# A change to a kernel

A Trainium2 kernel in raw Bass. Each change is traced through the code before it is run; then its result is given, and at the end why.

## The inputs

The reference program's inputs, by name, type and shape:

~~~text
x: float32 [32, 128, 2048]
itok_B_1_7: int32 [32]
itok_B_1_14: int32 [32]
L0_cond_weight: float32 [2048, 2048]
L0_cond_bias: float32 [2048]
L0_cond_lora_a_weights: float32 [8, 16, 2048]
L0_cond_lora_b_weights: float32 [8, 2048, 16]
L0_cond_scaling_factors: float32 [8]
L1_cond_weight: float32 [16, 2048, 2048]
~~~

## The kernel

This version passes the check below. Parts that the changes do not touch are left out, as marked.

~~~python
from contextlib import ExitStack
import concourse.bass as bass
from concourse import mybir
F32 = mybir.dt.float32
F32R = mybir.dt.float32r
I32 = mybir.dt.int32
ALU = mybir.AluOpType
P = 128
NB = 32
T = 16
HT = 8
G = 4
NG = 2
NQ = 8
NA = 8
RANK = 16
NW = 16
C1 = 4
PART = (1, 0, 3, 2)
NU = 8
K = 7
NRAW = 8
NS = 6
NOST = 4
IDS = 5 * NB + 3
STEP = 2048.0
WARM = 12
MM = 0.2267
STEP_US = 48 * MM
LEAD = 13.0
X_ROLE = {"b11": (0, 0), "b12": (0, 1), "b21": (1, 0), "b22": (1, 1)}
W_ROLE = {"a11": (0, 0), "a12": (0, 1), "a21": (1, 0), "a22": (1, 1)}
X_PLAIN = (("x", 0, 0), ("x", 1, 0), ("x", 0, 0), ("t", 0), ("x", 1, 1), ("x", 1, 1), ("t", 1))
X_ADDED = {2: (0, 1), 3: (1, 1), 4: (0, 1), 6: (1, 0)}
X_SAVED = {2: 0, 3: 1}
W_PLAIN = (("w", 0, 0), ("w", 0, 1), ("s", 0), ("s", 1), ("s", 2), ("s", 3), ("w", 1, 1))
UNIT = (1, 0, -1, 0, 1, 0, 1)
SLOT = ({"X": 0, "Y": 1, "Q": 2, "Z": 1}, {"X": 2, "Y": 1, "Q": 0, "Z": 1})
TARGET = ("X", "Y", "Q", "X", "X", "Z", "X")
HOME = {"Y": (0, 0), "Z": (0, 1), "X": (1, 0), "Q": (1, 1)}
MADE_OF = ((1, 0), (1, 1), (0, 0))
MADE = (("m1", 1, 0), ("m2", 0, 2), ("m3", 2, 1))
MADE_FROM = 10.0
MADE_EVERY = 12.5
LATE = (("m4", 1, 3),)
LATE_FROM = 2
class Eight:
    t = ("b11", "b21", "b11", "b21", "b12", "b22", "b12", "b22")
    w = ("a11", "a12", "a21", "a22", "a11", "a12", "a21", "a22")
    blk = (None, 0, None, 2, None, 1, None, 3)
    new_t = (0, 1, 4, 5)
    fresh = (0, 2, 4, 6)
    turn = (0, 2, 4, 6)
    first = (1, 3, 5, 7)
    last = {0: 1, 2: 3, 1: 5, 3: 7}
    x_need = ("b11", "b21", "b12", "b22")
    x_done = (("b11", 0), ("b21", 1), ("b12", 4), ("b22", 5))
    w_need = ("a11", "a12", "a21", "a22")
    w_done = (("a11", 4), ("a12", 5), ("a21", 6), ("a22", 7))
class Seven:
    t = ("b11", "b21", "b11", "b11", "b12", "b22", "b21")
    w = ("a11", "a12", "a11", "a21", "a11", "a12", "a22")
    blk = (0, 0, 1, 3, 3, 1, 2)
    new_t = (0, 1, 2, 3, 4, 5, 6)
# ... lines 65 to 69 left out
    x_done = (("b11", 3), ("b12", 4), ("b22", 5), ("b21", 6))
    w_need = ("a21", "a22", "a11", "a12")
    w_done = (("a21", 3), ("a11", 4), ("a12", 5), ("a22", 6))
PLAIN = (0,)
FORM = [Eight if q in PLAIN else Seven for q in range(NG * K)]
STEPS = [(q, i) for q in range(NG * K) for i in range(len(FORM[q].t))]
NSTEP = len(STEPS)
BEGIN = [STEPS.index((q, 0)) for q in range(NG * K)]
TILES = [(role, h) for role in FORM[2].w_need for h in range(2)]
def last_step(q, blk):
    return BEGIN[q] + FORM[q].last[blk]
def evicts(s):
    q, i = STEPS[s]
    return FORM[q].blk[i] is not None
# ... lines 84 to 90 left out
        before = [u for u in range(s) if sets[u] == side]
# ... lines 92 to 107 left out
SETS, X_SLOT, X_STEP, PRIOR_EV, PRIOR_X = place_steps()
def place_tiles(needs, dones):
    slots, freed = [dict(zip(needs[0], range(4)))], [{}]
    for q in range(1, NG * K):
        was = dones[q - 1]
        slots.append({role: slots[-1][old] for role, (old, _) in zip(needs[q], was)})
        freed.append({role: (old, BEGIN[q - 1] + i) for role, (old, i) in zip(needs[q], was)})
    return slots, freed
XS, X_FREED = place_tiles([f.x_need for f in FORM], [f.x_done for f in FORM])
WS, W_FREED = place_tiles([f.w_need for f in FORM], [f.w_done for f in FORM])
# ... lines 118 to 126 left out
    late = {0: {(1, 1): [8, 9], (1, 2): [10], (2, 0): [11], (2, 1): [12], (3, 0): [13], (3, 1): [14], (4, 0): [15]},
            2: {(1, 2): [8], (2, 2): [9], (3, 2): [10], (4, 1): [11], (4, 2): [12], (5, 2): [13], (6, 2): [14],
                (7, 2): [15]}}
# ... lines 130 to 145 left out
def cost_of(b):
    if b[0] == "S":
        return (12 if b[4] == 0 else 6) * MM
    return {"W": 12 * MM, "LA": 2.1, "LB": 0.24}[b[0]]
def program(nc, xt, x1, a0, w0, w1, bt, bias, ids, scal, eye, out):
# ... lines 151 to 157 left out
    end1 = te[at["W", NSTEP - 1, 3]]
    def t_of(s):
        if s < 0:
            return s * STEP_US
        return ts[at["W", s, 0]] if s < NSTEP else end1 + (s - NSTEP) * STEP_US
    def ev_key(s, ot):
        return te[at["W", s, ot if s == NSTEP - 1 else 3]] + 0.4 + 0.1 * ot
    def made_key(p):
        return MADE_FROM + MADE_EVERY * p
    def late_key(p):
        return t_of(BEGIN[2] + LATE_FROM + p) + 5.0
    def s_slot(b):
        return (3 * b[3] + b[4]) % NS
    def yadd_key(q, ot):
        key = te[at["LB", q, ot]] + 0.3
        if q == 0 and ot >= HT:
            key = max(key, end1 + (7.4 if ot < 12 else 17.0) + 0.2 * ot)
        return key
    def first_free(n):
        if n < 4:
            return max(s for s in range(NSTEP) if X_SLOT[s] == n // 2)
        return max(w for w in range(2 * NSTEP) if w % 3 == n - 4) // 2
    splits = []
    for s, (q, i) in enumerate(STEPS):
        for h in range(2):
            key = t_of(s) + (24 * h - 48) * MM + (3.2 if FORM[q] is Seven and (i, h) == (4, 0) else 0.25)
            splits.append((key - (6.0 if s == 0 else 0.0), "W", (s, h)))
        if X_STEP[s] == s:
            for c in range(2):
                splits.append((t_of(s - 1) + 0.2 + 1.6 * c - (6.0 if s == 0 else 0.0), "T", (s, c)))
    weights = [b for b in blocks if b[0] == "S"]
    for n, b in enumerate(weights):
# ... lines 190 to 197 left out
    for q in range(NQ):
        for b in range(G):
            for half in range(2):
                if q == 0 and half == 0:
                    key = te[at["LB", 0, 7]] + 3.2 + 1.2 * b
                elif q == 0:
                    for part in range(2):
                        key = yadd_key(0, 11 + 4 * part) + 1.0 + 1.0 * b
                        splits.append((key, "Y", (0, 1, b, part)))
                    continue
                else:
                    key = te[at["S", q - 1, C1 - 1, 7 if half else 3, 2]] + (1.0 if half else 0.5) + 4.0 * b
                splits.append((key, "Y", (q, half, b, 2)))
        for half in range(2):
            for pair in range(2):
                if q == 0:
                    key = t_of(NSTEP - 2) + 3.0 + pair if half == 0 else te[at["LB", 0, 7]] + 0.3 + 8.3 * pair
                elif half == 0:
                    key = ts[at["S", q - 1, 1, 0, 0]] - 10.0 + 4.0 * pair
# ... lines 217 to 222 left out
    def lo_key(*what):
        return split_key[what] + 1.2
    loads = []
    for q in range(NG * K):
        n = q % K
        for role in X_ROLE:
            for c in range(2):
                if q == 0:
                    key = -30.0 + {"b11": 1.5, "b21": 6.0, "b12": 16.0, "b22": 18.0}[role] + 1.2 * c
                else:
                    key = lo_key("T", X_FREED[q][role][1], c) + 1.5
                loads.append((key, "x", (q, role, c)))
                if n in X_SAVED:
                    loads.append((key + 22.0, "xsave", (q, role, c)))
        for role in W_ROLE:
            for h in range(2):
                if q == 0:
                    key = -30.0 + {"a11": 1.0, "a12": 4.0, "a21": 10.0, "a22": 13.0}[role] + 1.2 * h
                else:
                    key = lo_key("W", W_FREED[q][role][1], h) + 1.5
                loads.append((key, "w", (q, role, h)))
    for p in range(8):
        for i in range(len(MADE_OF)):
            loads.append((made_key(p) - 12.0 + 0.1 * i, "made", (p, i)))
        for n, (_, i, _) in enumerate(MADE):
            loads.append((made_key(p) + 3.0 + 3.0 * n, "keep", (p, i)))
        for i in range(2):
            loads.append((late_key(p) - 12.0 + 0.1 * i, "late", (p, i)))
        for n, (_, i, _) in enumerate(LATE):
            loads.append((late_key(p) + 3.0 + 3.0 * n, "later", (p, i)))
    tile_no = [None] * NRAW
    free_at = []
    for role in ("a21", "a11", "a12", "a22"):
        for h in range(2):
            step = BEGIN[-1] + dict(FORM[-1].w_done)[role]
            free_at.append((WS[NG * K - 1][role] * 2 + h, lo_key("W", step, h) + 1.0, ("W", step, h)))
    free_at = {k: (key, what) for k, key, what in free_at}
    raw_user = {k: what for k, (_, what) in free_at.items()}
    free_at = {k: key for k, (key, _) in free_at.items()}
    raw_of, raw_prior, raw_fill, fills = {}, {}, {}, [0] * NRAW
    for key, kind, index in splits:
        if kind not in ("S", "BS"):
            continue
        what = (kind, *index)
        k = min(free_at, key=lambda i: free_at[i])
        raw_of[what], raw_prior[what] = k, raw_user[k]
        fills[k] += 32 if kind == "BS" else 16
        raw_fill[what] = fills[k]
        loads.append((free_at[k], "raw", what))
        raw_user[k], free_at[k] = what, key + 1.5
    adds, sums = [], []
    for q in range(NG * K):
        n, s0 = q % K, BEGIN[q]
        for role in ("a11", "a22"):
            for h in range(2):
                if UNIT[n]:
                    if q == 0:
                        key = {"a11": -28.0, "a22": 0.0}[role] + 4.0 * h
                    else:
                        key = lo_key("W", W_FREED[q][role][1], h) + 11.0
                    adds.append((key, "unit", (q, role, h)))
        if n in X_ADDED:
            for role in X_ROLE:
                for c in range(2):
                    adds.append((lo_key("T", X_FREED[q][role][1], c) + 10.5, "acc", (q, role, c)))
        if FORM[q] is Eight:
            continue
        for h in range(2):
            adds.append((t_of(s0 - 2 + h) + 0.3, "s1", (q, h)))
            adds.append((t_of(s0 + h) + 0.3, "s2", (q, h)))
            adds.append((t_of(s0 + 2) + 0.3 + 2.5 * h, "s4", (q, h)))
            adds.append((t_of(s0 + 3) + 0.3 + 2.5 * h, "s3", (q, h)))
        for c in range(2):
            sums.append((t_of(s0 - 1) + 6.0 + 0.1 * c, "t3", (q, c)))
            sums.append((t_of(s0 - 1) + 8.3 if c == 0 else t_of(s0) + 6.5, "t2", (q, c)))
            sums.append((t_of(s0) + 8.0 + 0.1 * c, "t4", (q, c)))
            sums.append((t_of(s0 + 1) + 8.0 + 0.1 * c, "t1", (q, c)))
    for g in range(NG):
        q3 = K * g + 3
        z_at = {0: (q3, 3), 1: (q3 + 1, 2), 3: (q3 + 1, 3), 2: (q3 + 1, 4)}
        if FORM[q3] is Eight:
            z_at = {0: (q3, 4), 2: (q3, 6), 1: (q3, 7), 3: (q3 + 1, 2)}
        w_at = {0: (q3 + 2, 2), 2: (q3 + 2, 3), 3: (q3 + 2, 4), 1: (q3 + 3, 2)}
        for blk in range(4):
            for oh in range(2):
                for name, (q, i) in (("z", z_at[blk]), ("w", w_at[blk])):
                    sums.append((t_of(BEGIN[q] + i) + 8.3 + 0.1 * oh, name, (g, blk, oh)))
    for p in range(8):
        for n, (kind, _, _) in enumerate(MADE):
            adds.append((made_key(p) + 3.0 * n, kind, (p,)))
        for n, (kind, _, _) in enumerate(LATE):
            adds.append((late_key(p) + 3.0 * n, kind, (p,)))
    for key, kind, index in splits:
        if kind == "S" and index[2] // 2 == PART[index[1]]:
            adds.append((key - 1.0, "eye", index))
    adds.sort(key=lambda t: (t[0], t[1], t[2]))
    pool_no, count = {}, 0
    for _, kind, index in adds:
        if kind not in ("acc", "more"):
            count += 1
            pool_no[(kind, *index)] = count
    sums.sort()
    sum_no = {(kind, *index): i + 1 for i, (_, kind, index) in enumerate(sums)}
    fast, slow = [], []
    for s, (q, i) in enumerate(STEPS):
        if evicts(s):
            for ot in range(4):
                (fast if q % K in (0, 2) and i in FORM[q].first else slow).append((ev_key(s, ot), s, ot))
# ... lines 331 to 334 left out
    def out_no(q, kc, b):
        return (q * C1 + kc) * G + b
    for g in range(NG):
        for name, n in (("Y", 1), ("Z", 5), ("X", 6), ("Q", 4)):
            for blk in range(4):
# ... lines 340 to 342 left out
                if name == "Z":
                    key = t_of(BEGIN[K * g + 6]) + (3.0 + 5.0 * blk if g == 0 else 1.5 * (0, 2, 3, 1)[blk] - 7.0)
                loads.append((key, "store", (g, name, blk)))
    la_key = ev_key(last_step(NG * K - 2, 2), 3) + 6.0
    for q in range(NQ):
        if q == 0:
            loads += [(la_key + kh, "la", (0, kh)) for kh in range(2)]
            for b in range(G):
                loads.append((la_key + 2.0, "xs", (0, 0, b)))
                loads.append((t_of(BEGIN[-1]) - 3.0, "xs", (0, 1, b)))
                loads.append((t_of(BEGIN[-1] + 3) + 5.0, "y", (0, 0, 2, b)))
                loads.append((ev_key(NSTEP - 2, 3) + 7.0, "y", (0, 1, 0, b)))
                loads.append((ev_key(NSTEP - 1, 3) + 3.0, "y", (0, 1, 1, b)))
        else:
            begin = ts[at["S", q - 1, 0, 0, 0]]
            first = te[at["LA", q - 1, 0]] + 45.0 if q > 1 else te[at["LA", 0, 0]] + 6.0
            second = te[at["LA", q - 1, 1]] + 30.0 if q > 1 else te[at["LA", 0, 1]] + 6.0
            loads.append((first, "la", (q, 0)))
            loads.append((second, "la", (q, 1)))
            for b in range(G):
                if q > 1:
                    loads.append((ts[at["S", q - 2, 2, 0, 0]] + 2.0 + 10.0 * b, "xs", (q, 0, b)))
                    loads.append((te[at["LA", q, 0]] + 0.5 + 5.0 * b, "xs", (q, 1, b)))
                    loads.append((lo_key("Y", q - 1, 0, b, 2) + 1.0 + 4.0 * b, "y", (q, 0, 2, b)))
                else:
                    loads.append((second + 2.0, "xs", (q, 0, b)))
                    loads.append((te[at["LA", q, 0]] + 0.5, "xs", (q, 1, b)))
                    loads.append((begin + 24.0 + 3.0 * b, "y", (q, 0, 2, b)))
                loads.append((begin + 46.0 + 9.0 * b, "y", (q, 1, 2, b)))
        for kc in range(C1):
            for b in range(G):
                end = te[at["S", q, kc, NU - 1, max(0, b - 1)]]
                loads.append((end + 3.0, "out", (q, kc, b)))
    loads.append((1.0, "const", ()))
    loads.sort(key=lambda t: (t[0], t[1], t[2]))
    with ExitStack() as ctx:
        def sem(name):
            return ctx.enter_context(nc.semaphore(name))
        def sb(name, shape, dt=F32, where=ctx):
            return where.enter_context(nc.sbuf_tensor(name, shape, dt))
# ... lines 383 to 390 left out
        with ExitStack() as one:
            acc = sb("acc", [P, 3, 4, 2048], where=one)
            xb = sb("xb", [P, 4, 2, 1024], where=one)
            wb = sb("wb", [P, 4, 2, 1024], where=one)
# ... lines 395 to 405 left out
        raw = wb[:].rearrange("p a b n -> p (a b) n")
        first = acc[:, 1, 1, :]
        wide = first[0:NB, 0:P]
        ids_i = first[0:NB, 128:128 + IDS].bitcast(I32)
# ... lines 410 to 415 left out
        near = first[0:NB, 640:704].rearrange("p (s n) -> p s n", s=2)
        base, pair, key_t = (first[0:NB, c:c + NB + 1] for c in (704, 740, 776))
        below, put, ones = (first[0:NB, c:c + NB] for c in (812, 844, 876))
        rank, odd_i = first[0:NB, 908:909], first[0:NB, 912:912 + NB + 1].bitcast(I32)
        pick = acc[:, 1, 2, 0:NB * NA].rearrange("p (b a) -> p b a", a=NA)
        bank = [ctx.enter_context(nc.psum_tensor(f"acc{i}", [P, 512], F32)) for i in range(8)]
        spare = 4 * (1 - SETS[0])
        acca, order_at = bank[spare + 3], bank[spare + 2]
        s_ids = sem("s_ids")
        s_eye = sem("s_eye")
        s_const = sem("s_const")
        s_ones = sem("s_ones")
        s_key = sem("s_key")
        s_count = sem("s_count")
        s_put = sem("s_put")
        s_order = sem("s_order")
        s_mask = sem("s_mask")
        s_xb = [[sem(f"s_xb{i}_{c}") for c in range(2)] for i in range(4)]
        s_xa = [[sem(f"s_xa{i}_{c}") for c in range(2)] for i in range(4)]
        s_xv = [[sem(f"s_xv{i}_{c}") for c in range(2)] for i in range(4)]
        s_wb = [[sem(f"s_wb{i}_{c}") for c in range(2)] for i in range(4)]
        s_ml = [[sem(f"s_ml{i}_{c}") for c in range(3)] for i in range(2)]
        s_mv = [[sem(f"s_mv{i}_{c}") for c in range(3)] for i in range(2)]
        s_dl = [[sem(f"s_dl{i}_{c}") for c in range(2)] for i in range(2)]
        s_dv = [[sem(f"s_dv{i}_{c}") for c in range(2)] for i in range(2)]
        s_y0 = [[sem(f"s_y0_{i}_{c}") for c in range(4)] for i in range(3)]
        s_pool = sem("s_pool")
        s_sum = sem("s_sum")
        s_hi = sem("s_hi")
        s_lo = sem("s_lo")
        s_mm = sem("s_mm")
        s_copy = sem("s_copy")
        s_ev = sem("s_ev")
        s_raw = [sem(f"s_raw{i}") for i in range(NRAW)]
        s_la = [sem(f"s_la{j}") for j in range(2)]
        s_xs = [sem(f"s_xs{j}") for j in range(2)]
        s_ys = [sem(f"s_ys{j}") for j in range(3)]
        s_low = sem("s_low")
        s_ya = sem("s_ya")
        s_ev1 = sem("s_ev1")
        s_out = [sem(f"s_out{i}") for i in range(NOST)]
        w_sums = nc.dram_tensor("w_sums", (4, 2, 2, 2, P, 1024), F32).ap()
        x_sums = nc.dram_tensor("x_sums", (NG, 2, 2, 2, 2, P, 1024), F32).ap()
        y0 = nc.dram_tensor("y0", (NB, 2, P, 1024), F32).ap()
# ... lines 460 to 470 left out
        def x_tile(q, role, c):
            return xb[:, XS[q][role], c, :]
        def w_tile(q, role, h):
            return wb[:, WS[q][role], h, :]
        def x_ready(eng, q, role, c):
            if (q, role) in added_no:
                eng.wait_ge(s_xa[XS[q][role]][c], added_no[q, role])
            else:
                eng.wait_ge(s_xb[XS[q][role]][c], 16 * (q + 1))
        def x_saved(eng, q, role, c):
            if (q, role) in saved_no:
                eng.wait_ge(s_xv[XS[q][role]][c], saved_no[q, role])
        def w_loaded(eng, q, role, h):
            eng.wait_ge(s_wb[WS[q][role]][h], 16 * (q + 1))
        def w_ready(eng, q, role, h):
            if ("unit", q, role, h) in pool_no:
                eng.wait_ge(s_pool, pool_no["unit", q, role, h])
            else:
                w_loaded(eng, q, role, h)
        def ev_done(eng, s, ot):
            eng.wait_ge(s_copy if (s, ot) in by_copy else s_ev, ev_no[s, ot])
        def blk_view(slot, blk):
            return acc[:, slot, blk, :].rearrange("p (b m) -> p b m", b=G)
        def tile_view(slot, blk, ot):
            return blk_view(slot, blk)[:, :, P * ot:P * ot + P]
        def made_tile(p, i):
            c = (4 * (p % 2) + i) * 1024
            return acc[:, 2].rearrange("p k n -> p (k n)")[:, c:c + 1024]
        def late_tile(p, i):
            return acc[:, 1, 1 + p % 2, 1024 * i:1024 * i + 1024]
        def late_blk(p, i):
            return 1 + p % 2
        def late_loaded(eng, p, i):
            eng.wait_ge(s_dl[p % 2][i], 16 * (p // 2 + 1))
        def late_kept(eng, p, i):
            eng.wait_ge(s_dv[p % 2][i], 16 * (p // 2 + 1))
        def sum_stored(eng, what, role, h):
            p = TILES.index((role, h))
            for _, i, n in MADE:
                if n == what:
                    made_kept(eng, p, i)
            for _, i, n in LATE:
                if n == what:
                    late_kept(eng, p, i)
        def made_loaded(eng, p, i):
            eng.wait_ge(s_ml[p % 2][i], 16 * (p // 2 + 1))
        def made_kept(eng, p, i):
            eng.wait_ge(s_mv[p % 2][i], 16 * (p // 2 + 1))
        def bank_at(s, ot):
            return bank[4 * SETS[s] + ot]
        def by_batch(t):
            return t[:].rearrange("p (b n) -> p b n", b=G)
        def lb_bank(q, ot):
            if ot < 8:
                return ot % 4
            return 4 + (ot % 4 if q else ot % 3)
        def la_bank(q):
            return bank[7] if q else bank[3]
        def acca_of(q, b):
            return la_bank(q)[32 * b:32 * b + 32, P * b:P * b + P]
        def s_bank(kc, b):
            return bank[4 * (kc % 2) + b]
        def x_half(q, kh, b):
            return ystage[:, 1, b, :] if (q, kh) == (0, 1) else xst[:, b, :]
        def load_order(eng, what, q):
            top = (NB, NW, NA, 2)[what]
            lo, hi = (G * q, G * q + G) if what < 3 else (q, q + 1)
            _, values = nc.values_load_multi_w_load_instructions(
                order_i[0:1, what, lo:hi], engines=[eng.engine], min_val=0, max_val=top - 1)
            return values
        def load_flags(eng, what, top):
            _, values = nc.values_load_multi_w_load_instructions(
                order_i[0:1, what, 0:NQ], engines=[eng.engine], min_val=0, max_val=top)
            return values
# ... lines 545 to 564 left out
        for n, (key, kind, index) in enumerate(splits):
# ... lines 566 to 571 left out
        for key, kind, index in sums:
# ... lines 573 to 586 left out
        for n, (_, what, _, index) in enumerate(vector_tasks):
# ... lines 588 to 597 left out
        def _(eng):
            registers = {}
            def order(what, q):
                if (what, q) not in registers:
                    registers.pop((what, q - 3), None)
                    registers[what, q] = load_order(eng, what, q)
                return registers[what, q]
# ... lines 605 to 621 left out
            def save_x(q, role, c):
                k, j = X_ROLE[role]
                x_ready(eng, q, role, c)
                eng.dma_start(x_sums[q // K, X_SAVED[q % K], k, j, c], x_tile(q, role, c))\
                    .then_inc(s_xv[XS[q][role]][c], 16)
            def load_w(q, role, h):
                n = q % K
                if q:
                    eng.wait_ge(s_lo, number["W", W_FREED[q][role][1], h] + 1)
                o, k = W_ROLE[role]
                what = W_PLAIN[n]
                if what[0] == "w":
                    src = w0[2 * what[1] + o, 2 * what[2] + k, h]
                else:
                    if q < K:
                        sum_stored(eng, what[1], role, h)
                    src = w_sums[what[1], o, k, h]
                eng.dma_start(w_tile(q, role, h), src).then_inc(s_wb[WS[q][role]][h], 16)
            def load_made(p, i):
                role, h = TILES[p]
                o, k = W_ROLE[role]
                if p >= 2:
                    eng.wait_ge(s_pool, pool_no[MADE[-1][0], p - 2])
                    if i in [tile for _, tile, _ in MADE]:
                        made_kept(eng, p - 2, i)
                big_o, big_k = MADE_OF[i]
                eng.dma_start(made_tile(p, i), w0[2 * big_o + o, 2 * big_k + k, h]).then_inc(s_ml[p % 2][i], 16)
            def keep_made(p, i):
                role, h = TILES[p]
                o, k = W_ROLE[role]
                for kind, tile, n in MADE:
                    if tile == i:
                        eng.wait_ge(s_pool, pool_no[kind, p])
                        eng.dma_start(w_sums[n, o, k, h], made_tile(p, i)).then_inc(s_mv[p % 2][i], 16)
            def load_late(p, i):
                role, h = TILES[p]
                o, k = W_ROLE[role]
                if p < 2:
                    eng.wait_ge(s_y0[1][late_blk(p, i)], 16)
                else:
                    eng.wait_ge(s_pool, pool_no[LATE[-1][0], p - 2])
                    if i in [tile for _, tile, _ in LATE]:
                        late_kept(eng, p - 2, i)
                if i == 0:
                    sum_stored(eng, 1, role, h)
                    src = w_sums[1, o, k, h]
                else:
                    big_o, big_k = ((0, 1), (0, 0), (1, 0))[i - 1]
                    src = w0[2 * big_o + o, 2 * big_k + k, h]
                eng.dma_start(late_tile(p, i), src).then_inc(s_dl[p % 2][i], 16)
            def keep_late(p, i):
                role, h = TILES[p]
                o, k = W_ROLE[role]
                for kind, tile, n in LATE:
                    if tile == i:
                        eng.wait_ge(s_pool, pool_no[kind, p])
                        eng.dma_start(w_sums[n, o, k, h], late_tile(p, i)).then_inc(s_dv[p % 2][i], 16)
            def store_y0(g, name, blk):
                slot, (big_o, big_j) = SLOT[g][name], HOME[name]
                o, j = blk // 2, blk % 2
                if name == "Q":
                    for oh in range(2):
                        eng.wait_ge(s_sum, sum_no["w", g, blk, oh])
                else:
                    s = last_step(K * g + {"Y": 1, "Z": 5, "X": 6}[name], blk)
                    for ot in range(4):
                        ev_done(eng, s, ot)
                b0 = 16 * g + 4 * (2 * big_j + j)
                dst = y0[b0:b0 + G, big_o, :, 512 * o:512 * o + 512].rearrange("b p n -> p b n")
                eng.dma_start(dst, blk_view(slot, blk)).then_inc(s_y0[slot][blk], 16)
            def y0_stored(slot, blks=range(4)):
                for blk in blks:
                    eng.wait_ge(s_y0[slot][blk], 64 if slot == 1 else 32)
# ... lines 695 to 711 left out
            for key, kind, index in loads:
# ... lines 713 to 715 left out
                if kind == "x":
                    if index[:2] != (0, "b11"):
                        load_x(*index)
                elif kind == "xsave":
                    save_x(*index)
                elif kind == "w":
                    load_w(*index)
                elif kind == "made":
                    load_made(*index)
                elif kind == "keep":
                    keep_made(*index)
                elif kind == "late":
                    load_late(*index)
                elif kind == "later":
                    keep_late(*index)
                elif kind == "store":
                    store_y0(*index)
                elif kind == "raw":
                    load_raw(index)
                elif kind == "la":
                    q, kh = index
                    if q == 0:
                        y0_stored(1)
                    else:
                        eng.wait_ge(s_mm, at["LA", q - 1, kh] + 1)
                    for b in range(G):
                        src = a0[bass.ds(order(2, q)[b], 1), b % 2, kh].rearrange("a p n -> (a p) n")
                        eng.dma_start(la_s[:, kh, b, :], src).then_inc(s_la[kh], 16)
                elif kind == "xs":
                    q, kh, b = index
                    if (q, kh, b) == (0, 1, 0):
# ... lines 747 to 781 left out
        def _(eng):
            eng.memset(tiny[:, 0:1], 0.0).then_inc(s_ones, 1)
            eng.memset(ones, 1.0).then_inc(s_ones, 1)
            eng.wait_ge(s_eye, 16)
            def beside(eng, s):
                if s in before_ev:
                    eng.wait_ge(*before_ev[s])
                eng.wait_ge(s_mm, at["W", s, 3] + 1)
            for key, kind, index in adds:
                if kind == "acc":
                    q, role, c = index
                    k, j = X_ROLE[role]
                    big_k, big_j = X_ADDED[q % K]
                    eng.wait_ge(s_xb[XS[q][role]][c], 16 * (q + 1))
                    eng.dma_start(x_tile(q, role, c), x1[q // K, 2 * big_k + k, 2 * big_j + j, c],
                                  accum_op=ALU.add).then_inc(s_xa[XS[q][role]][c], 16)
                    continue
                if kind == "unit":
                    q, role, h = index
                    w_loaded(eng, q, role, h)
                    v = w_tile(q, role, h).rearrange("p (s n) -> p s n", s=2)[:, :, 256 * h:256 * h + P]
                    ins = eng.tensor_tensor(v, v, eye_s[:], ALU.add if UNIT[q % K] > 0 else ALU.subtract)
                elif kind == "s1":
                    q, h = index
                    beside(eng, BEGIN[q] - 3 + h)
                    w_loaded(eng, q, "a21", h)
                    w_ready(eng, q, "a22", h)
                    a21, a22 = w_tile(q, "a21", h), w_tile(q, "a22", h)
                    ins = eng.tensor_tensor(a21, a21, a22, ALU.add)
                elif kind == "s2":
                    q, h = index
                    beside(eng, BEGIN[q] - 1 + h)
                    eng.wait_ge(s_lo, number["W", BEGIN[q], h] + 1)
                    eng.wait_ge(s_pool, pool_no["s1", q, h])
                    s1, a11 = w_tile(q, "a21", h), w_tile(q, "a11", h)
                    ins = eng.tensor_tensor(a11, s1, a11, ALU.subtract)
                elif kind == "s4":
                    q, h = index
                    beside(eng, BEGIN[q] + 1)
                    eng.wait_ge(s_lo, number["W", BEGIN[q] + 1, h] + 1)
                    eng.wait_ge(s_pool, pool_no["s2", q, h])
                    s2, a12 = w_tile(q, "a11", h), w_tile(q, "a12", h)
                    ins = eng.tensor_tensor(a12, a12, s2, ALU.subtract)
                elif kind == "s3":
                    q, h = index
                    beside(eng, BEGIN[q] + 2)
                    eng.wait_ge(s_lo, number["W", BEGIN[q] + 2, h] + 1)
                    eng.wait_ge(s_pool, pool_no["s4", q, h])
                    s2, a22 = w_tile(q, "a11", h), w_tile(q, "a22", h)
                    ins = eng.tensor_tensor(s2, a22, s2, ALU.subtract)
                elif kind == "m1":
                    p, = index
                    a21, a22 = made_tile(p, 0), made_tile(p, 1)
                    made_loaded(eng, p, 0)
                    made_loaded(eng, p, 1)
                    ins = eng.tensor_tensor(a22, a21, a22, ALU.subtract)
                elif kind == "m2":
                    p, = index
                    a21, a11 = made_tile(p, 0), made_tile(p, 2)
                    made_loaded(eng, p, 2)
                    eng.wait_ge(s_pool, pool_no["m1", p])
                    ins = eng.tensor_tensor(a21, a11, a21, ALU.add)
                elif kind == "m3":
                    p, = index
                    a22, a11 = made_tile(p, 1), made_tile(p, 2)
                    made_loaded(eng, p, 2)
                    eng.wait_ge(s_pool, pool_no["m2", p])
                    ins = eng.tensor_tensor(a11, a11, a22, ALU.add)
                elif kind == "m4":
                    p, = index
                    s1, a12 = late_tile(p, 0), late_tile(p, 1)
                    late_loaded(eng, p, 0)
                    late_loaded(eng, p, 1)
                    ins = eng.tensor_tensor(a12, s1, a12, ALU.subtract)
                else:
                    q, kc, u, j = index
                    what = ("S", q, kc, u, j)
                    eng.wait_ge(s_raw[raw_of[what]], raw_fill[what])
                    t, c = raw[:, raw_of[what], :], 2 * u % 4
                    for s2 in range(2):
                        v = t[:, 512 * s2 + P * (c + s2):512 * s2 + P * (c + s2) + P]
                        ins = eng.tensor_tensor(v, v, eye_s[:, 0], ALU.add)
                ins.then_inc(s_pool, 1)
        @block.scalar
        def _(eng):
# ... lines 867 to 870 left out
            for key, what, n, index in scalar_tasks:
                if what == "ev1":
# ... lines 873 to 876 left out
                    eng.copy(ost[:, n % NOST, :], s_bank(kc, b)[:]).then_inc(s_ev1, 1)
                    continue
                if what == "ev":
                    s, ot = index
# ... lines 881 to 885 left out
                    elif k == 2:
                        for p in (6, 7):
                            eng.wait_ge(s_pool, pool_no[MADE[-1][0], p])
                            for _, tile, _ in MADE:
                                made_kept(eng, p, tile)
                    eng.wait_ge(s_mm, at["W", s, ot] + 1)
                    eng.copy(tile_view(slot, blk, ot), by_batch(bank_at(s, ot))).then_inc(s_copy, 1)
                    continue
                kind = splits[n][1]
                if kind == "W":
# ... lines 896 to 899 left out
                    else:
                        eng.wait_ge(s_pool, pool_no[("s2", "s1", "s3", "s4")[i - 2], q, h])
                    tile = 2 * s + h - 3
                    if tile >= 0:
# ... lines 904 to 939 left out
                else:
                    q, kc, u, j = index
                    what = ("S", q, kc, u, j)
                    if ("eye", q, kc, u, j) in pool_no:
                        eng.wait_ge(s_pool, pool_no["eye", q, kc, u, j])
                    else:
                        eng.wait_ge(s_raw[raw_of[what]], raw_fill[what])
# ... lines 947 to 954 left out
        def _(eng):
# ... lines 956 to 960 left out
            eng.scalar_tensor_tensor(out=base, in0=row_f, scalar=float(NB), in1=index_row,
                                     op0=ALU.mult, op1=ALU.add).then_inc(s_key, 1)
            eng.wait_ge(s_count, 1)
            before, after = (acca[0:NB, c:c + NB + 1] for c in (0, NB + 1))
# ... lines 965 to 968 left out
            eng.scalar_tensor_tensor(out=pair, in0=odd_i, scalar=STEP, in1=after,
                                     op0=ALU.mult, op1=ALU.add).then_inc(s_key, 1)
            eng.wait_ge(s_key, 6)
            eng.scalar_tensor_tensor(out=key_t, in0=pair, scalar=STEP, in1=base,
                                     op0=ALU.min, op1=ALU.subtract).then_inc(s_key, 1)
            eng.wait_ge(s_key, 7)
            eng.tensor_scalar(below, key_t[:, 0:NB], key_t[:, NB:NB + 1], 0.0, ALU.is_gt, ALU.add, accum_out=rank)\
                .then_inc(s_key, 1)
            eng.wait_ge(s_key, 8)
            eng.tensor_scalar(put, places, rank[:, 0:1], None, ALU.is_equal).then_inc(s_key, 1)
            eng.tensor_copy(wide, id7_col.to_broadcast([NB, P])).then_inc(s_key, 1)
            for key, what, n, index in vector_tasks:
                if what == "order":
# ... lines 982 to 989 left out
                    eng.tensor_tensor(order_i[:, 3, 0:NQ], quads[:, :, 2], quads[:, :, 3], ALU.not_equal)\
                        .then_inc(s_order, 1)
                    continue
                if what == "mask":
                    eng.wait_ge(s_const, 32)
# ... lines 995 to 1000 left out
                    eng.wait_ge(s_mask, 2)
                    eng.tensor_reduce(mask[:], pick, mybir.AxisListType.X, ALU.add).then_inc(s_mask, 1)
                    eng.wait_ge(s_mask, 3)
                    continue
                if what in ("t1", "t2", "t3", "t4"):
                    q, c = index
# ... lines 1007 to 1012 left out
                    elif what == "t2":
                        eng.wait_ge(s_lo, number["T", BEGIN[q], c] + 1)
                        eng.wait_ge(s_sum, sum_no["t3", q, c])
                        x_saved(eng, q, "b11", c)
                        ins = eng.tensor_tensor(b11, b11, b12, ALU.add)
                    elif what == "t4":
                        eng.wait_ge(s_lo, number["T", BEGIN[q] + 1, c] + 1)
                        eng.wait_ge(s_sum, sum_no["t2", q, c])
                        x_saved(eng, q, "b21", c)
                        ins = eng.tensor_tensor(b21, b21, b11, ALU.subtract)
                    else:
                        eng.wait_ge(s_lo, number["T", BEGIN[q] + 2, c] + 1)
                        eng.wait_ge(s_sum, sum_no["t4", q, c])
                        ins = eng.tensor_tensor(b11, b22, b11, ALU.subtract)
                    ins.then_inc(s_sum, 1)
                    continue
                if what in ("z", "w"):
                    g, blk, oh = index
                    cols = slice(256 * oh, 256 * oh + 256)
                    x, q, z = (blk_view(SLOT[g][name], blk)[:, :, cols] for name in ("X", "Q", "Z"))
                    s = last_step(K * g + (3 if what == "z" else 4), blk)
                    ev_done(eng, s, 2 * oh + 1)
                    if what == "z":
                        for ot in (2 * oh, 2 * oh + 1):
                            ev_done(eng, last_step(K * g + 2, blk), ot)
                        eng.wait_ge(s_y0[1][blk], 16 * (2 * g + 1))
                        if g == 0:
                            for p in (6, 7):
                                for _, tile, _ in LATE:
                                    if late_blk(p, tile) == blk:
                                        late_kept(eng, p, tile)
                                if any(late_blk(p, i) == blk for i in range(2)):
                                    eng.wait_ge(s_pool, pool_no[LATE[-1][0], p])
                        eng.tensor_tensor(z, x, q, ALU.add).then_inc(s_sum, 1)
                    else:
                        eng.wait_ge(s_sum, sum_no["z", g, blk, oh])
                        eng.tensor_tensor(q, x, q, ALU.add).then_inc(s_sum, 1)
                    continue
                if what == "low":
                    q, = index
                    eng.wait_ge(s_mm, at["LA", q, 1] + 1)
                    if q:
                        eng.wait_ge(s_mm, at["LB", q - 1, T - 1] + 1)
# ... lines 1056 to 1067 left out
                    ins.then_inc(s_low, 1)
                    continue
                if what == "yadd":
                    q, ot = index
# ... lines 1072 to 1078 left out
                    eng.scalar_tensor_tensor(out=v, in0=by_batch(bank[lb_bank(q, ot)]), scalar=bias_s[:, ot:ot + 1],
                                             in1=v, op0=ALU.add, op1=ALU.add).then_inc(s_ya, 1)
                    continue
                if what == "ev":
                    s, ot = index
# ... lines 1084 to 1101 left out
                    else:
                        ev_done(eng, BEGIN[q] + {1: 0, 4: 3, 5: 2}[i], ot)
                    eng.wait_ge(s_mm, at["W", s, ot] + 1)
                    got = by_batch(bank_at(s, ot))
# ... lines 1106 to 1110 left out
                    else:
                        ins = eng.tensor_tensor(dst, src, got, ALU.subtract if k in (3, 5) else ALU.add)
                    ins.then_inc(s_ev, 1)
                    continue
# ... lines 1115 to 1254 left out
def kernel(x, itok_B_1_7, itok_B_1_14, L0_cond_weight, L0_cond_bias, L0_cond_lora_a_weights,
# ... lines 1256 to 1271 left out
    arrays = {
# ... lines 1273 to 1280 left out
        "ids": c(np.hstack([np.tile(id14, (NB, 1)), id14[:, None], np.tile(at, (NB, 1)), at[:, None],
                            np.asarray(itok_B_1_7)[:, None], at[:, None] < at, STEP * (at[:, None] > at),
                            np.tile(places, (NB, 1))]).astype(np.int32)),
        "scal": c(np.broadcast_to(np.concatenate([np.asarray(L0_cond_scaling_factors), np.arange(NA)])
                                  .astype(np.float32), (P, 2 * NA))),
        "eye": np.tile(np.eye(P, dtype=np.float32), (1, 2)),
    }
    nc = bacc.Bacc("TRN2", target_bir_lowering=False, num_devices=1, dynamic_dma_scratch_size=1024)
    aps = {name: nc.dram_tensor(name, a.shape, mybir.dt.from_np(a.dtype), kind="ExternalInput").ap()
           for name, a in arrays.items()}
    o = nc.dram_tensor("out", (NB, P, T * P), F32, kind="ExternalOutput").ap()
# ... lines 1292 to 1295 left out
~~~

## The check

Each version is built for the chip and then run in the instruction-level simulator with its race detector on. The run must end, and the outputs must be finite and agree with the reference within bounds. A version can fail by a data race, a semaphore race, a deadlock, NaN or inf, wrong values, a read of memory that it has not written, or a refusal by the build. The simulator fills memory that was never written with NaN and refuses most reads of bytes that still belong to an earlier tile.

## Change 1, to the kernel above

~~~diff
--- before.py
+++ after.py
@@ -39,11 +39,12 @@
 TARGET = ("X", "Y", "Q", "X", "X", "Z", "X")
 HOME = {"Y": (0, 0), "Z": (0, 1), "X": (1, 0), "Q": (1, 1)}
 MADE_OF = ((1, 0), (1, 1), (0, 0))
-MADE = (("m1", 1, 0), ("m2", 0, 2), ("m3", 2, 1))
+MADE = (("m1", 1, 0), ("m3", 2, 1))
 MADE_FROM = 10.0
-MADE_EVERY = 12.5
+MADE_EVERY = 11.5
 LATE = (("m4", 1, 3),)
 LATE_FROM = 2
+LATE_LEAD = 10.0
 class Eight:
     t = ("b11", "b21", "b11", "b21", "b12", "b22", "b12", "b22")
     w = ("a11", "a12", "a21", "a22", "a11", "a12", "a21", "a22")
@@ -247,9 +248,10 @@
         for n, (_, i, _) in enumerate(MADE):
             loads.append((made_key(p) + 3.0 + 3.0 * n, "keep", (p, i)))
         for i in range(2):
-            loads.append((late_key(p) - 12.0 + 0.1 * i, "late", (p, i)))
+            loads.append((late_key(p) - LATE_LEAD + 0.1 * i, "late", (p, i)))
         for n, (_, i, _) in enumerate(LATE):
             loads.append((late_key(p) + 3.0 + 3.0 * n, "later", (p, i)))
+        loads.append((t_of(BEGIN[2] + 1) + 5.0 * p, "base", (p,)))
     tile_no = [None] * NRAW
     free_at = []
     for role in ("a21", "a11", "a12", "a22"):
@@ -312,6 +314,7 @@
             adds.append((made_key(p) + 3.0 * n, kind, (p,)))
         for n, (kind, _, _) in enumerate(LATE):
             adds.append((late_key(p) + 3.0 * n, kind, (p,)))
+        adds.append((t_of(BEGIN[2] + 4) + 7.0 + 10.0 * p, "more", (p,)))
     for key, kind, index in splits:
         if kind == "S" and index[2] // 2 == PART[index[1]]:
             adds.append((key - 1.0, "eye", index))
@@ -436,8 +439,10 @@
         s_wb = [[sem(f"s_wb{i}_{c}") for c in range(2)] for i in range(4)]
         s_ml = [[sem(f"s_ml{i}_{c}") for c in range(3)] for i in range(2)]
         s_mv = [[sem(f"s_mv{i}_{c}") for c in range(3)] for i in range(2)]
-        s_dl = [[sem(f"s_dl{i}_{c}") for c in range(2)] for i in range(2)]
-        s_dv = [[sem(f"s_dv{i}_{c}") for c in range(2)] for i in range(2)]
+        s_dl = [[sem(f"s_dl{i}_{c}") for c in range(2)] for i in range(3)]
+        s_dv = [[sem(f"s_dv{i}_{c}") for c in range(2)] for i in range(3)]
+        s_base = sem("s_base")
+        s_more = [sem(f"s_more{i}") for i in range(8)]
         s_y0 = [[sem(f"s_y0_{i}_{c}") for c in range(4)] for i in range(3)]
         s_pool = sem("s_pool")
         s_sum = sem("s_sum")
@@ -497,13 +502,13 @@
             c = (4 * (p % 2) + i) * 1024
             return acc[:, 2].rearrange("p k n -> p (k n)")[:, c:c + 1024]
         def late_tile(p, i):
-            return acc[:, 1, 1 + p % 2, 1024 * i:1024 * i + 1024]
+            return acc[:, 1, 1 + p % 3, 1024 * i:1024 * i + 1024]
         def late_blk(p, i):
-            return 1 + p % 2
+            return 1 + p % 3
         def late_loaded(eng, p, i):
-            eng.wait_ge(s_dl[p % 2][i], 16 * (p // 2 + 1))
+            eng.wait_ge(s_dl[p % 3][i], 16 * (p // 3 + 1))
         def late_kept(eng, p, i):
-            eng.wait_ge(s_dv[p % 2][i], 16 * (p // 2 + 1))
+            eng.wait_ge(s_dv[p % 3][i], 16 * (p // 3 + 1))
         def sum_stored(eng, what, role, h):
             p = TILES.index((role, h))
             for _, i, n in MADE:
@@ -512,6 +517,8 @@
             for _, i, n in LATE:
                 if n == what:
                     late_kept(eng, p, i)
+            if what == 2:
+                eng.wait_ge(s_more[p], 16)
         def made_loaded(eng, p, i):
             eng.wait_ge(s_ml[p % 2][i], 16 * (p // 2 + 1))
         def made_kept(eng, p, i):
@@ -656,12 +663,12 @@
             def load_late(p, i):
                 role, h = TILES[p]
                 o, k = W_ROLE[role]
-                if p < 2:
+                if p < 3:
                     eng.wait_ge(s_y0[1][late_blk(p, i)], 16)
                 else:
-                    eng.wait_ge(s_pool, pool_no[LATE[-1][0], p - 2])
+                    eng.wait_ge(s_pool, pool_no[LATE[-1][0], p - 3])
                     if i in [tile for _, tile, _ in LATE]:
-                        late_kept(eng, p - 2, i)
+                        late_kept(eng, p - 3, i)
                 if i == 0:
                     sum_stored(eng, 1, role, h)
                     src = w_sums[1, o, k, h]
@@ -676,6 +683,10 @@
                     if tile == i:
                         eng.wait_ge(s_pool, pool_no[kind, p])
                         eng.dma_start(w_sums[n, o, k, h], late_tile(p, i)).then_inc(s_dv[p % 2][i], 16)
+            def base_sum(p):
+                role, h = TILES[p]
+                o, k = W_ROLE[role]
+                eng.dma_start(w_sums[2, o, k, h], w0[o, k, h]).then_inc(s_base, 16)
             def store_y0(g, name, blk):
                 slot, (big_o, big_j) = SLOT[g][name], HOME[name]
                 o, j = blk // 2, blk % 2
@@ -728,6 +739,8 @@
                     load_late(*index)
                 elif kind == "later":
                     keep_late(*index)
+                elif kind == "base":
+                    base_sum(*index)
                 elif kind == "store":
                     store_y0(*index)
                 elif kind == "raw":
@@ -796,6 +809,14 @@
                     eng.dma_start(x_tile(q, role, c), x1[q // K, 2 * big_k + k, 2 * big_j + j, c],
                                   accum_op=ALU.add).then_inc(s_xa[XS[q][role]][c], 16)
                     continue
+                if kind == "more":
+                    p, = index
+                    role, h = TILES[p]
+                    o, k = W_ROLE[role]
+                    eng.wait_ge(s_base, 128)
+                    eng.dma_start(w_sums[2, o, k, h], w0[2 + o, k, h], accum_op=ALU.add,
+                                  max_dma_last_dim=4096).then_inc(s_more[p], 16)
+                    continue
                 if kind == "unit":
                     q, role, h = index
                     w_loaded(eng, q, role, h)
@@ -835,17 +856,11 @@
                     made_loaded(eng, p, 0)
                     made_loaded(eng, p, 1)
                     ins = eng.tensor_tensor(a22, a21, a22, ALU.subtract)
-                elif kind == "m2":
-                    p, = index
-                    a21, a11 = made_tile(p, 0), made_tile(p, 2)
-                    made_loaded(eng, p, 2)
-                    eng.wait_ge(s_pool, pool_no["m1", p])
-                    ins = eng.tensor_tensor(a21, a11, a21, ALU.add)
                 elif kind == "m3":
                     p, = index
                     a22, a11 = made_tile(p, 1), made_tile(p, 2)
                     made_loaded(eng, p, 2)
-                    eng.wait_ge(s_pool, pool_no["m2", p])
+                    eng.wait_ge(s_pool, pool_no["m1", p])
                     ins = eng.tensor_tensor(a11, a11, a22, ALU.add)
                 elif kind == "m4":
                     p, = index
@@ -1037,7 +1052,7 @@
                             ev_done(eng, last_step(K * g + 2, blk), ot)
                         eng.wait_ge(s_y0[1][blk], 16 * (2 * g + 1))
                         if g == 0:
-                            for p in (6, 7):
+                            for p in (5, 6, 7):
                                 for _, tile, _ in LATE:
                                     if late_blk(p, tile) == blk:
                                         late_kept(eng, p, tile)
~~~

### Trace

1. The diff, hunk by hunk:
   - Constants: `m2` leaves `MADE`, `MADE_EVERY` goes from 12.5 to 11.5, and `LATE_LEAD = 10.0` is new.
   - Loads: the late loads come 10 us ahead instead of 12, and eight "base" entries are new.
   - Adds: eight "more" entries are new.
   - Semaphores: `s_dl` and `s_dv` grow from 2 to 3 rows, and `s_base` and `s_more[8]` are new.
   - Helpers: `late_tile`, `late_blk`, `late_loaded` and `late_kept` use `p % 3`, so `acc[:, 1, 1..3]` is used. `sum_stored` waits on `s_more[p]` for sum 2.
   - `load_late`: threshold `p < 3`, reuse distance 3.
   - `base_sum`: a DRAM to DRAM copy into `w_sums[2]`, with its dispatch.
   - "more" on gpsimd: an accumulating DMA into `w_sums[2]`.
   - `m2` branch gone, and `m3` waits for `m1`.
   - z task: waits cover p = 5, 6, 7.

2. Does anything still need `m2`? Previously `m2` stored a11 + a21 as sum 2 from made tile 0. `m3` reads tiles 1 and 2 only, and its wait is now `pool_no["m1", p]`. `load_made(p, 0)` for p >= 2 waits on `pool_no["m3", p - 2]`. The `m3` instruction waits for `m1`, and `m1` is the last reader of tile 0. `keep_made(p, 0)` is no longer scheduled, and the waits on it vanish with the `MADE` loops. This removal is consistent.

3. Is `w_sums[2]` ordered? The eight base copies raise `s_base` to 8 * 16 = 128, and every "more" waits for 128, the full total, so all copies have landed. The accumulate is issued from gpsimd, which the Trainium skill's DMA page requires for per-element accumulate. Each p has its own region and its own `s_more[p]`. `sum_stored(2)` waits for 16. The value is w0[o,k] + w0[2+o,k], that is a11 + a21, which matches `m2`. Whether the builder takes `max_dma_last_dim` is not printed. Ordering here closes.

4. Semaphore count: two 3x2 arrays add 4, `s_base` adds 1 and `s_more` adds 8, so 13 more on about 102 listed. That stays below the 256 on the core, of which some are reserved.

5. Do the late producers match their waits? The waits are now
   `eng.wait_ge(s_dl[p % 3][i], 16 * (p // 3 + 1))` and `eng.wait_ge(s_dv[p % 3][i], 16 * (p // 3 + 1))`.
   The load at the end of `load_late` lies between two hunks and is unaltered:
   `eng.dma_start(late_tile(p, i), src).then_inc(s_dl[p % 2][i], 16)`.
   The store in `keep_late` appears in a hunk as context, also unaltered:
   `.then_inc(s_dv[p % 2][i], 16)`.
   So the increments reach rows 0 and 1 only, while the waits use rows 0, 1 and 2.

6. First trips by hand.
   - p = 0: both loads raise `s_dl[0][0]` and `s_dl[0][1]` to 16. `m4` waits for row 0 >= 16 and passes.
   - p = 1: the loads raise row 1 to 16. `m4` waits for row 1 >= 16 and passes.
   - p = 2: the loads go into `acc[:, 1, 3]` and raise row 0 from 16 to 32. `m4` calls `late_loaded(eng, 2, 0)`, which is `s_dl[2][0] >= 16`.
   - p = 5: its loads would raise row 1, and its wait would be `s_dl[2][0] >= 32`.
   - p = 7: its loads would raise row 1, and its wait would be `s_dl[1][0] >= 48`.
   No printed line increments `s_dl[2]`, so its value stays 0.

7. Could the reused row 0 be reported as a semaphore race before that? The p = 2 load increments `s_dl[0]` while the p = 0 wait is on 16. On the loads queue, "later" (0, 1) has key late_key(0) + 3. The p = 2 load has key late_key(2) - 10, about late_key(0) + 11.8, since STEP_US is 10.88. "later" (0, 1) waits on `s_pool` for m4 of p = 0, which itself needed both row 0 waits. The p = 2 increment therefore follows the met waits. For row 1, "later" (1, 1) at late_key(0) + 13.9 precedes the p = 3 load at about + 22.6. No ambiguous increment appears.

8. Could data be overwritten first? The p = 3 load reuses block 1. It waits for m4 of p = 0, and for tile 1 also for `s_dv[0][1] >= 16`, which `keep_late(0, 1)` supplies. "later" for p = 2 comes at about + 24.8, after this wait, so its row 0 increment cannot stand in for it. The p = 2 tile is new ground, guarded by `s_y0[1][3] >= 16`, that is the stored Y block 3. No race precedes the stall.

9. What depends on m4 of p = 2? The gpsimd program issues `adds` in order. m4(2) has key t_of(19) + 5, and the first "more" has t_of(19) + 7, so the stall comes before any accumulate. The engine stays there, and every later unit, s1 to s4 and eye add sits behind it. The loads queue reaches "later" (2, 1), which waits on `s_pool` for m4(2), and stops as well. The matmul weights of later products then never arrive.

10. Other instances of the same fault: the z task for g = 0 now takes p = 5, whose `late_kept` is `s_dv[2][1] >= 32`, also never incremented. `sum_stored` for sum 3 at p = 2 waits on `s_dv[2][1] >= 16`, likewise unmet.

11. Weighing: the missing increments of `s_dl[2]` are certain on every schedule and are met first, at m4 of p = 2. The unprinted treatment of `max_dma_last_dim` is a small chance of a refusal at build. `load_x`, `load_raw` and the planning code are partly left out, but none of them has a printed reason to raise `s_dl`. The forecast is a hang: gpsimd waits for ever on `s_dl[2][0]`, and the loads queue waits on gpsimd.

Verdict before the run: it deadlocks (chance of passing: 2 in 100).

### Result

The version deadlocked.

~~~text
DeadlockException: Deadlock detected!
simulate(): machine quiescent with 5 timeline(s) still parked — deadlock:
  Core 0: PL is stuck at I-10133 (EventSemaphore, just before kernel.py:870): s_dl2_0 (Sem157) is 0 and must be >= 16. Nothing found on this core adds to it.
  Core 0: PE is stuck at I-21568 (EventSemaphore, just before kernel.py:1183): s_lo (Sem189) is 83 and must be >= 84. DVE I-16173 (TensorTensor, kernel.py:1138) would add 1, but comes 4 instructions after I-16166, where DVE is stuck; 1172 more instructions would add to it.
  Core 0: ACT is stuck at I-11702 (EventSemaphore, just before kernel.py:968): s_wb1_1 (Sem136) is 48 and must be >= 64. SP I-344 (DMACopy, kernel.py:646) would add 16, but comes 2 instructions after I-341, where SP is stuck; 10 more instructions would add to it.
  Core 0: SP is stuck at I-341 (DMACopy, kernel.py:685): s_pool (Sem186) is 42 and must be >= 43. PL I-10134 (TensorTensor, kernel.py:870) would add 1, but comes 1 instruction after I-10133, where PL is stuck; 309 more instructions would add to it.
  Core 0: DVE is stuck at I-16166 (EventSemaphore, just before kernel.py:1027): s_xv1_0 (Sem127) is 16 and must be >= 32. SP I-353 (DMACopy, kernel.py:632) would add 16, but comes 7 instructions after I-341, where SP is stuck; 2 more instructions would add to it.
~~~

## Trying a fix

Steps 5, 6 and 9 found this: `s_dl2_0` at 0 against 16 on PL is `s_dl[2][0]`, awaited by m4 of p = 2, and SP's `s_pool` 42 against 43 follows. Both increments, `s_dl[p % 2][i]` and `s_dv[p % 2][i]`, need the waits' modulus 3.

~~~diff
--- before.py
+++ after.py
@@ -676,5 +676,5 @@
                     big_o, big_k = ((0, 1), (0, 0), (1, 0))[i - 1]
                     src = w0[2 * big_o + o, 2 * big_k + k, h]
-                eng.dma_start(late_tile(p, i), src).then_inc(s_dl[p % 2][i], 16)
+                eng.dma_start(late_tile(p, i), src).then_inc(s_dl[p % 3][i], 16)
             def keep_late(p, i):
                 role, h = TILES[p]
@@ -683,5 +683,5 @@
                     if tile == i:
                         eng.wait_ge(s_pool, pool_no[kind, p])
-                        eng.dma_start(w_sums[n, o, k, h], late_tile(p, i)).then_inc(s_dv[p % 2][i], 16)
+                        eng.dma_start(w_sums[n, o, k, h], late_tile(p, i)).then_inc(s_dv[p % 3][i], 16)
             def base_sum(p):
                 role, h = TILES[p]
~~~

Each late load and store now raises the row that its wait reads: 48 at most on rows 0 and 1, 32 on row 2, with reuse ordered by m4 and `late_kept` of p - 3. The build already took `max_dma_last_dim`. What remains untested lies behind the stall: the accumulating DMAs into `w_sums[2]`, their timing against the weight loads, and the z waits on p = 5, 6, 7. By hand these close, so a pass is likely. Chance of passing: 88 in 100.

The patched version passed the check.

The pass confirms that the two increments were the whole fault, and it shows that the accumulating DMAs and the z waits behind the stall hold in the simulator; the patched version was not run on a chip. The patch cures the fault, adds no wait, and gives up no part of the change. The run did not test the `s_dv` hunk alone, so its need rests on the code. No other printed place needs mending.

## Why change 1 failed

A `wait_ge` for a value above what its semaphore holds can end only if some instruction increments that semaphore. This follows from the code, and the message says that nothing was found that adds to it. In the kernel before the change, waits and increments both used `p % 2`, and that agreement protected these lines.

A chip would hang too: by the code no instruction raises that semaphore, and the Trainium skill's page on debugging hangs names unsatisfiable semaphore waits as a cause (not run on a chip).

The trace in hindsight. The forecast was right, and by the real cause. Steps 5, 6 and 9 decided it and hold on that point.

Step 9 has one false phrase, "the stall comes before any accumulate": the "acc" DMAs of product 2 accumulate into x tiles freed at steps 11 to 14, before step 19 in key order. The "more" accumulates come after the stall, and so do the "acc" DMAs of products 4 and 6.

Step 10's `s_dv` fault is real by the code, and the patched version mends it too. The open doubt on `max_dma_last_dim` is settled: the failing version built, and the patched version passed with that argument unchanged. The parts left out did not carry the verdict.

To carry over. When a ring of buffers goes from two slots to three, list every increment and every wait on its semaphores and check that both use the new modulus, including increments on lines between the hunks of the diff.
